# Tracking of the attention-score gathers in the attention stage: completion semaphores, issue order and waits

A Trainium2 kernel in raw Bass, reviewed for correctness before it was run.

## The reference

~~~python
import numpy as np
import jax
import jax.numpy as jnp
def _softmax(x, axis=-1):
    return jax.nn.softmax(x, axis=axis)
def _gelu(x):
    return jax.nn.gelu(x, approximate=True)
def _silu(x):
    return jax.nn.silu(x)
def _sigmoid(x):
    return jax.nn.sigmoid(x)
def _layernorm(x, axis=-1, eps=1e-05):
    m = jnp.mean(x, axis=axis, keepdims=True)
    v = jnp.var(x, axis=axis, keepdims=True)
    return (x - m) / jnp.sqrt(v + eps)
def _scatter_add(tgt, idx, src, axis=0):
    return tgt.at[idx].add(src)
def _segment_sum(src, seg, n):
    return jax.ops.segment_sum(src, seg, n)
kernel_name = 'mk_gnn_ffn_d2_gnn_r8_13be2c'
def setup_inputs(seed: int=0):
    np.random.seed(seed)
    _w = jnp.asarray
    def _rec_inputs():
        import jax
        import jax.numpy as jnp
        _gk = jax.random.key(seed)
        x = -0.0003019 + 1 * jax.random.normal(jax.random.fold_in(_gk, 1), (2500, 1024), jnp.float32)
        src = jax.random.randint(jax.random.fold_in(_gk, 2), (40000,), 0, 2500, jnp.int32)
        dst = jnp.minimum((2500 * jax.random.uniform(jax.random.fold_in(_gk, 3), (40000,)) ** 2.0).astype(jnp.int32), 19999)
        _o = jnp.argsort(dst, stable=True)
        src = src[_o]
        dst = dst[_o]
        edge_weight = jax.random.uniform(jax.random.fold_in(_gk, 12), (40000,), jnp.float32, 0.0, 0.999998)
        return (x, src, dst, edge_weight)
    x, src, dst, edge_weight = _rec_inputs()
    def _L0_gnn_setup():
        import jax, jax.numpy as jnp
        import numpy as np
        N_NODES = 2500
        N_EDGES = 40000
        F_IN = 1024
        F_OUT = 1024
        key = jax.random.key(seed)
        k1, k2, k3, k4, k5 = jax.random.split(key, 5)
        x = jax.random.normal(k1, (N_NODES, F_IN), dtype=jnp.float32)
        std = 1.0 / np.sqrt(F_OUT)
        W = jax.random.uniform(k2, (F_IN, F_OUT), minval=-std, maxval=std, dtype=jnp.float32)
        edge_w = jax.random.uniform(k3, (N_EDGES,), dtype=jnp.float32)
        src = jax.random.randint(k4, (N_EDGES,), 0, N_NODES, dtype=jnp.int32)
        dst = jax.random.randint(k5, (N_EDGES,), 0, N_NODES, dtype=jnp.int32)
        return {'x': x, 'W': W, 'edge_w': edge_w, 'src': src, 'dst': dst}
    _L0_gnn_all = _L0_gnn_setup()
    _L0_gnn_in = {k: v for k, v in _L0_gnn_all.items() if k in ('W',)}
    del _L0_gnn_all
    def _L0_ffn_setup():
        import jax, jax.numpy as jnp
        import numpy as np
        LN_EPS = 1e-05
        def layer_norm(x, g, b):
            mu = jnp.mean(x, axis=-1, keepdims=True)
            var = jnp.mean(jnp.square(x - mu), axis=-1, keepdims=True)
            return (x - mu) * jax.lax.rsqrt(var + LN_EPS) * g + b
        def ternary_quant(w):
            scale = 1.0 / jnp.clip(jnp.mean(jnp.abs(w)), 1e-05)
            wq = jnp.clip(jnp.round(w * scale), -1.0, 1.0) / scale
            return w + jax.lax.stop_gradient(wq - w)
        key = jax.random.key(seed)
        ks = jax.random.split(key, 3)
        dim, hidden = (1024, 512)
        B, S = (8, 1024)
        x = jax.random.normal(ks[0], (B, S, dim), dtype=jnp.float32)
        w1 = jax.random.normal(ks[1], (hidden, dim), dtype=jnp.float32) * 0.02
        w2 = jax.random.normal(ks[2], (dim, hidden), dtype=jnp.float32) * 0.02
        return {'x': x, 'ln1_g': jnp.ones((dim,), jnp.float32), 'ln1_b': jnp.zeros((dim,), jnp.float32), 'w1': w1, 'b1': jnp.zeros((hidden,), jnp.float32), 'ln2_g': jnp.ones((hidden,), jnp.float32), 'ln2_b': jnp.zeros((hidden,), jnp.float32), 'w2': w2, 'b2': jnp.zeros((dim,), jnp.float32)}
    _L0_ffn_all = _L0_ffn_setup()
    _L0_ffn_in = {k: v for k, v in _L0_ffn_all.items() if k in ('ln1_g', 'ln1_b', 'w1', 'b1', 'ln2_g', 'ln2_b', 'w2', 'b2')}
    del _L0_ffn_all
    def _L1_gnn_setup():
        import jax, jax.numpy as jnp
        import numpy as np
        N, IN_FEAT, OUT_FEAT, HEADS, E = (2500, 1024, 256, 4, 40000)
        NEG_SLOPE = 0.2
        key = jax.random.key(seed)
        k1, k2, k3, k4, k5, k6 = jax.random.split(key, 6)
        h = jax.random.normal(k1, (N, IN_FEAT), dtype=jnp.float32)
        src = jax.random.randint(k2, (E,), 0, N, dtype=jnp.int32)
        dst = jax.random.randint(k3, (E,), 0, N, dtype=jnp.int32)
        W = jax.random.normal(k4, (HEADS, IN_FEAT, OUT_FEAT), dtype=jnp.float32) * (1.0 / np.sqrt(IN_FEAT))
        a_l = jax.random.normal(k5, (HEADS, OUT_FEAT), dtype=jnp.float32) * (1.0 / np.sqrt(OUT_FEAT))
        a_r = jax.random.normal(k6, (HEADS, OUT_FEAT), dtype=jnp.float32) * (1.0 / np.sqrt(OUT_FEAT))
        return {'h': h, 'W': W, 'a_l': a_l, 'a_r': a_r, 'src': src, 'dst': dst}
    _L1_gnn_all = _L1_gnn_setup()
    _L1_gnn_in = {k: v for k, v in _L1_gnn_all.items() if k in ('W', 'a_l', 'a_r')}
    del _L1_gnn_all
    def _L1_ffn_setup():
        import jax, jax.numpy as jnp
        import numpy as np
        D = 1024
        H = 256
        E = 8
        TOP_K = 2
        N_SHARED = 1
        B, S = (2, 1024)
        key = jax.random.key(seed)
        ks = jax.random.split(key, 12)
        sc = 0.02
        return {'hidden': jax.random.normal(ks[0], (B, S, D), jnp.float32), 'router_w': jax.random.normal(ks[1], (D, E), jnp.float32) * sc, 'router_b': jnp.zeros((E,), jnp.float32), 'sw1': jax.random.normal(ks[2], (D, H), jnp.float32) * sc, 'sb1': jnp.zeros((H,), jnp.float32), 'sw2': jax.random.normal(ks[3], (H, D), jnp.float32) * sc, 'sb2': jnp.zeros((D,), jnp.float32), 'rw1': jax.random.normal(ks[4], (E, D, H), jnp.float32) * sc, 'rb1': jnp.zeros((E, H), jnp.float32), 'rw2': jax.random.normal(ks[5], (E, H, D), jnp.float32) * sc, 'rb2': jnp.zeros((E, D), jnp.float32)}
    _L1_ffn_all = _L1_ffn_setup()
    _L1_ffn_in = {k: v for k, v in _L1_ffn_all.items() if k in ('router_w', 'router_b', 'sw1', 'sb1', 'sw2', 'sb2', 'rw1', 'rb1', 'rw2', 'rb2')}
    del _L1_ffn_all
    return {'x': x, 'src': src, 'dst': dst, 'edge_weight': edge_weight, 'L0_gnn_W': _L0_gnn_in['W'], 'L0_ffn_ln1_g': _L0_ffn_in['ln1_g'], 'L0_ffn_ln1_b': _L0_ffn_in['ln1_b'], 'L0_ffn_w1': _L0_ffn_in['w1'], 'L0_ffn_b1': _L0_ffn_in['b1'], 'L0_ffn_ln2_g': _L0_ffn_in['ln2_g'], 'L0_ffn_ln2_b': _L0_ffn_in['ln2_b'], 'L0_ffn_w2': _L0_ffn_in['w2'], 'L0_ffn_b2': _L0_ffn_in['b2'], 'L1_gnn_W': _L1_gnn_in['W'], 'L1_gnn_a_l': _L1_gnn_in['a_l'], 'L1_gnn_a_r': _L1_gnn_in['a_r'], 'L1_ffn_router_w': _L1_ffn_in['router_w'], 'L1_ffn_router_b': _L1_ffn_in['router_b'], 'L1_ffn_sw1': _L1_ffn_in['sw1'], 'L1_ffn_sb1': _L1_ffn_in['sb1'], 'L1_ffn_sw2': _L1_ffn_in['sw2'], 'L1_ffn_sb2': _L1_ffn_in['sb2'], 'L1_ffn_rw1': _L1_ffn_in['rw1'], 'L1_ffn_rb1': _L1_ffn_in['rb1'], 'L1_ffn_rw2': _L1_ffn_in['rw2'], 'L1_ffn_rb2': _L1_ffn_in['rb2']}
def reference(x, src, dst, edge_weight, L0_gnn_W, L0_ffn_ln1_g, L0_ffn_ln1_b, L0_ffn_w1, L0_ffn_b1, L0_ffn_ln2_g, L0_ffn_ln2_b, L0_ffn_w2, L0_ffn_b2, L1_gnn_W, L1_gnn_a_l, L1_gnn_a_r, L1_ffn_router_w, L1_ffn_router_b, L1_ffn_sw1, L1_ffn_sb1, L1_ffn_sw2, L1_ffn_sb2, L1_ffn_rw1, L1_ffn_rb1, L1_ffn_rw2, L1_ffn_rb2):
    import jax
    import jax.numpy as jnp
    def _L0_gnn_ref(x, W, edge_w, src, dst):
        import jax, jax.numpy as jnp
        import numpy as np
        N_NODES = 2500
        N_EDGES = 40000
        F_IN = 1024
        F_OUT = 1024
        support = jnp.matmul(x, W)
        messages = support[src] * edge_w[:, None]
        out = jax.ops.segment_sum(messages, dst, num_segments=N_NODES)
        return out
    def _L0_ffn_ref(x, ln1_g, ln1_b, w1, b1, ln2_g, ln2_b, w2, b2):
        import jax, jax.numpy as jnp
        import numpy as np
        LN_EPS = 1e-05
        def layer_norm(x, g, b):
            mu = jnp.mean(x, axis=-1, keepdims=True)
            var = jnp.mean(jnp.square(x - mu), axis=-1, keepdims=True)
            return (x - mu) * jax.lax.rsqrt(var + LN_EPS) * g + b
        def ternary_quant(w):
            scale = 1.0 / jnp.clip(jnp.mean(jnp.abs(w)), 1e-05)
            wq = jnp.clip(jnp.round(w * scale), -1.0, 1.0) / scale
            return w + jax.lax.stop_gradient(wq - w)
        h = layer_norm(x, ln1_g, ln1_b)
        h = jnp.einsum('bsd,hd->bsh', h, ternary_quant(w1)) + b1
        h = jax.nn.gelu(h, approximate=False)
        h = layer_norm(h, ln2_g, ln2_b)
        out = jnp.einsum('bsh,dh->bsd', h, ternary_quant(w2)) + b2
        return out
    def _L1_gnn_ref(h, W, a_l, a_r, src, dst):
        import jax, jax.numpy as jnp
        import numpy as np
        N, IN_FEAT, OUT_FEAT, HEADS, E = (2500, 1024, 256, 4, 40000)
        NEG_SLOPE = 0.2
        z = jnp.einsum('ni,hif->nhf', h, W)
        el = jnp.einsum('nhf,hf->nh', z, a_l)
        er = jnp.einsum('nhf,hf->nh', z, a_r)
        e = jax.nn.leaky_relu(el[src] + er[dst], NEG_SLOPE)
        m = jax.ops.segment_max(e, dst, num_segments=N)
        ex = jnp.exp(e - m[dst])
        s = jax.ops.segment_sum(ex, dst, num_segments=N)
        alpha = ex / s[dst]
        out = jax.ops.segment_sum(alpha[:, :, None] * z[src], dst, num_segments=N)
        return out.reshape(N, HEADS * OUT_FEAT)
    def _L1_ffn_ref(hidden, router_w, router_b, sw1, sb1, sw2, sb2, rw1, rb1, rw2, rb2):
        import jax, jax.numpy as jnp
        import numpy as np
        D = 1024
        H = 256
        E = 8
        TOP_K = 2
        N_SHARED = 1
        B, S = (2, 1024)
        b, s, d = hidden.shape
        T = b * s
        flat = hidden.reshape(T, d)
        router_logits = flat @ router_w + router_b
        router_probs = jax.nn.softmax(router_logits, axis=-1)
        topk_probs, topk_idx = jax.lax.top_k(router_probs, TOP_K)
        weights = jnp.zeros_like(router_probs).at[jnp.arange(T)[:, None], topk_idx].add(topk_probs)
        sh = jax.nn.gelu(flat @ sw1 + sb1, approximate=False)
        shared_out = (sh @ sw2 + sb2) / N_SHARED
        h1 = jax.nn.gelu(jnp.einsum('td,edh->teh', flat, rw1) + rb1[None], approximate=False)
        expert_out = jnp.einsum('teh,ehd->ted', h1, rw2) + rb2[None]
        mixed = jnp.einsum('ted,te->td', expert_out, weights)
        return (shared_out + mixed).reshape(b, s, d)
    x = x + _L0_gnn_ref(_layernorm(x, axis=-1), L0_gnn_W, edge_weight, src, dst)
    x = x + _L0_ffn_ref(_layernorm(x, axis=-1)[None], L0_ffn_ln1_g, L0_ffn_ln1_b, L0_ffn_w1, L0_ffn_b1, L0_ffn_ln2_g, L0_ffn_ln2_b, L0_ffn_w2, L0_ffn_b2)[0]
    x = x + _L1_gnn_ref(_layernorm(x, axis=-1), L1_gnn_W, L1_gnn_a_l, L1_gnn_a_r, src, dst)
    x = x + _L1_ffn_ref(_layernorm(x, axis=-1)[None], L1_ffn_router_w, L1_ffn_router_b, L1_ffn_sw1, L1_ffn_sb1, L1_ffn_sw2, L1_ffn_sb2, L1_ffn_rw1, L1_ffn_rb1, L1_ffn_rw2, L1_ffn_rb2)[0]
    return x
_drawn_inputs = setup_inputs
def setup_inputs(seed=0):
    import zlib
    import numpy as np
    out = dict(_drawn_inputs(seed))
    spreads = {'L0_ffn_ln1_g': (1.0, 0.2),
     'L0_ffn_ln1_b': (0.0, 0.476),
     'L0_ffn_b1': (0.0, 0.1),
     'L0_ffn_ln2_g': (1.0, 0.2),
     'L0_ffn_ln2_b': (0.0, 0.383),
     'L0_ffn_b2': (0.0, 0.1),
     'L1_ffn_router_b': (0.0, 0.8),
     'L1_ffn_sb1': (0.0, 0.729),
     'L1_ffn_sb2': (0.0, 0.1),
     'L1_ffn_rb1': (0.0, 0.8),
     'L1_ffn_rb2': (0.0, 0.422)}
    factors = {}
    for name, (base, spread) in spreads.items():
        noise = np.random.default_rng([zlib.crc32(name.encode()), seed]).standard_normal(out[name].shape)
        drawn = base * np.exp(spread * noise) if base else spread * noise
        out[name] = jnp.asarray(drawn.astype(out[name].dtype))
    for name, factor in factors.items():
        out[name] = (out[name] * factor).astype(out[name].dtype)
    return out
~~~

## The kernel before

This version passed the check below.

Parts that the change does not touch are left out, as marked.

~~~python
from contextlib import ExitStack
import concourse.bass as bass
from concourse import mybir
F32 = mybir.dt.float32
F32R = mybir.dt.float32r
BF16 = mybir.dt.bfloat16
I32 = mybir.dt.int32
U32 = mybir.dt.uint32
ALU = mybir.AluOpType
ACT = mybir.ActivationFunctionType
AX = mybir.AxisListType
P = 128
N_NODES = 2500
N_EDGES = 40000
D = 1024
KD = D // P
HALF = 512
EPS = 1e-5
NT = -(-N_NODES // P)
LAST = N_NODES - (NT - 1) * P
NPAD = NT * P
EP, EC = 125, 320
GT = 2
NG = (N_EDGES + NT * (GT * P - 1)) // (GT * P)
NE = NG * GT
LISTS = 4
HID = 512
KH = HID // P
HEADS = 4
HF = D // HEADS
SLOPE = 0.2
BIG = 1e30
FAR = 1e6
NATIVE = 3
AHEAD = 4
EXPERTS = 8
EH = 256
TOPK = 2
NPAIR = NT * TOPK
PG = (N_NODES * TOPK + EXPERTS * (GT * P - 1)) // (GT * P)
PG += PG % 2
PT = PG * GT
BATCH = 16
BATCHES = (BATCH,) * (NE // BATCH - 1) + (BATCH // 2, BATCH // 2)
NB = len(BATCHES)
BATCH_AT = tuple(sum(BATCHES[:b]) for b in range(NB))
BATCH_OF = tuple(b for b in range(NB) for _ in range(BATCHES[b]))
SPLIT_BEFORE = {max(0, at - 7): b for b, at in enumerate(BATCH_AT)}
TURN_BEFORE = {max(0, at - 5): b for b, at in enumerate(BATCH_AT)}
COPY_BEFORE = {max(0, at - 4): b for b, at in enumerate(BATCH_AT)}
PRODUCTS = 6 * KD
Z_FIRST = 80
FIRST_NORM = ((0, 3, 0), (3, 7, 2), (7, 13, 6), (13, 20, 12))
FIRST_STATS = {0: (3, 4), 1: (5, 6), 2: (7, 8), 3: (9, 10), 4: (11,), 5: (12,), 6: (13, 14), 7: (15,), 8: (16,),
               9: (17,), 10: (18,), 11: (19,)}
SECOND_NORM = ((0, 10, 16), (10, 20, 26))
PLACED = 124
SCATTERED = EC - PLACED
RING = 6
RANK_STEPS = ((0, 4), (4, 11), (11, NT))
FIRST_PLACED = 3
SORT_STEPS = NT + 3
LAST_PLACED = 26
class Named(dict):
    __getattr__ = dict.__getitem__
class Steps:
    def __init__(self, eng, sem):
        self.eng, self.sem, self.n = eng, sem, 0
    def done(self, ins):
        ins.then_inc(self.sem, 1)
        self.n = self.n + 1
    def link(self, ins):
        self.done(ins)
        self.eng.wait_ge(self.sem, self.n)
def at_least(eng, sem, value):
    if not isinstance(value, int) or value > 0:
        eng.wait_ge(sem, value)
class Item:
    def __init__(self, j, unroll, off):
        self.j, self.unroll, self.off = j, unroll, off
        self.i = j * unroll + off
    def buf(self, count):
        return self.off % count
    def turn(self, count):
        return self.j * (self.unroll // count) + self.off // count
def in_steps(eng, count, unroll, body, steps=None, per_step=0, lead=1):
    turns = count // unroll
    assert turns * unroll == count
    def step(j, b, first, last):
        def item(lag):
            if (first and b < lag) or (last and b >= lag):
                return None
            return Item(j, unroll, b - lag)
        body(item, b)
    for j in range(lead):
        for b in range(unroll):
            step(j, b, j == 0, False)
    entry = steps.n if steps else 0
    with eng.Fori(lead, turns - 1) as j:
        if steps:
            steps.n = entry + (j - lead) * (unroll * per_step)
        for b in range(unroll):
            step(j, b, False, False)
    if steps:
        steps.n = entry + (turns - 1 - lead) * unroll * per_step
    for b in range(unroll):
        step(turns - 1, b, False, False)
    for b in range(unroll):
        step(turns, b, False, True)
class Alloc:
    def __init__(self, nc, ctx):
        self.nc, self.ctx, self.sems = nc, ctx, []
        ctx.callback(self.end)
    def end(self):
        if self.sems:
            self.nc.clear_and_free_semaphores(self.sems)
            self.nc.all_engine_barrier()
    def sb(self, name, shape, dt=F32):
        return self.ctx.enter_context(self.nc.sbuf_tensor(name, shape, dt))
    def psum(self, name, shape, dt=F32):
        return self.ctx.enter_context(self.nc.psum_tensor(name, shape, dt))
    def sem(self, name):
        self.sems.append(self.nc.alloc_semaphore(name))
        return self.sems[-1]
def split_products(pe, out, lefts, rights, chunks, start=True, stop=True):
    for k in range(chunks):
        (lh, ll), (rh, rl) = lefts(k), rights(k)
        for n, (x, y) in enumerate(((lh, rh), (lh, rl), (ll, rh))):
            mm = pe.matmul(out, x, y, start=start and k == 0 and n == 0, stop=stop and k == chunks - 1 and n == 2)
    return mm
def stage_sort_and_project(nc, g):
    with ExitStack() as ctx:
        a = Alloc(nc, ctx)
        sb, sem = a.sb, a.sem
        tile_bytes = 4 * D
        w_hi = nc.alloc_sbuf_tensor_at("w0_hi", [P, KD, D], F32R, offset=g.x_at)
        w_lo = nc.alloc_sbuf_tensor_at("w0_lo", [P, KD, D], F32R, offset=g.x_at + KD * tile_bytes)
        w_raw = nc.alloc_sbuf_tensor_at("w0_raw", [P, KD, D], F32, offset=g.x_at + KD * tile_bytes)
        hi = nc.alloc_sbuf_tensor_at("z0_hi", [P, 2, KD, P], F32R, offset=g.x_at + 2 * KD * tile_bytes)
        lo = nc.alloc_sbuf_tensor_at("z0_lo", [P, 2, KD, P], F32R, offset=g.x_at + (2 * KD + 2) * tile_bytes)
        x_ring, xn, zout, raw = (sb(n, [P, 2, D]) for n in ("z0_x", "z0_xn", "z0_zout", "raw"))
        stats, mv = sb("z0_stats", [P, 2, 2, 6]), sb("z0_mv", [P, 2, 2])
        std, rstd, nmr = (sb(f"z0_{n}", [P, 2]) for n in ("std", "rstd", "nmr"))
        dst_i, bucket_i = sb("dst_i", [P, EC], I32), sb("bucket_i", [P, EC], I32)
# ... lines 145 to 192 left out
        SUMS, QUANTS, SCORES = 0, 8, 16
# ... lines 194 to 662 left out
def stage_first_ffn(nc, g):
    with ExitStack() as ctx:
# ... lines 665 to 691 left out
        STEPS = 2 * NT + 6
# ... lines 693 to 878 left out
                        scales(first, end, mv, std, rstd, nmr, rstd_ready)
                for k, (first, end, at) in enumerate(SECOND_NORM):
                    if at == s:
                        dve.wait_ge(std2_ready, k + 1)
                        scales(first, end, mv2, std2, rstd2, nmr2, rstd2_ready)
                if s == 0:
                    shift_in_parts()
                    dve.wait_ge(bias_summed, 1)
                    v.scalar_tensor_tensor(out=b1[:], in0=h1[:, 0, :], scalar=g.unit[:, 0:1], in1=b1[:], op0=ALU.mult,
                                           op1=ALU.add).then_inc(bias_ready, 1)
                if s == 2:
                    dve.wait_ge(bias_summed, 2)
                    dve.wait_ge(late_in, 32)
                    v.scalar_tensor_tensor(out=b2, in0=h2[:, 0].rearrange("p h n -> p (h n)"), scalar=g.unit[:, 1:2],
                                           in1=b2, op0=ALU.mult, op1=ALU.add).then_inc(bias_ready, 1)
                if s > 3:
                    low(s)
                n = tile_of(s, 3)
                if n is not None:
                    dve.wait_ge(h1_ready, n + 1)
                    if n == 0:
                        dve.wait_ge(bias_ready, 1)
                    v.scalar_tensor_tensor(out=hidden[:, n, :], in0=h1[:, n % 2, :], scalar=g.unit[:, 0:1], in1=b1[:],
                                           op0=ALU.mult, op1=ALU.add).then_inc(pre_ready, 1)
                n = tile_of(s, 5)
                if n is not None:
                    dve.wait_ge(hidden_ready, n + 1)
                    at_least(dve, mv2_ready, n - 1)
                    st.link(v.bn_stats(stats2[:, n % 2, 0, :], hidden[:, n, :]))
                    v.bn_aggr(mv2[:, n, :], stats2[:, n % 2, 0, :]).then_inc(mv2_ready, 1)
                for n in FIRST_STATS.get(s, ()):
                    first_stats(n)
                n = tile_of(s, 2, 1)
                if n is not None:
                    dve.wait_ge(hi2_ready, n + 1)
                    v.tensor_tensor(lo2[:, n % 2].rearrange("p k n -> p (k n)"), turned[:, n % 2, :],
                                    hi2[:, n % 2].bitcast(F32).rearrange("p k n -> p (k n)"), ALU.subtract).then_inc(lo2_ready, 1)
                n = tile_of(s, 4, 1)
                if n is not None:
                    dve.wait_ge(h2_ready, n + 1)
                    dve.wait_ge(shifted, n + 1)
                    v.scalar_tensor_tensor(out=g.x_all[:, n, :], in0=h2[:, n % 2].rearrange("p h n -> p (h n)"),
                                           scalar=g.unit[:, 1:2], in1=g.x_all[:, n, :], op0=ALU.mult,
                                           op1=ALU.add).then_inc(x_ready, 1)
                n = tile_of(s, 5, 1)
                if n is not None:
                    dve.wait_ge(x_ready, n + 1)
                    at_least(dve, x_mv_ready, n - 1)
                    st.done(v.bn_stats(stats3[:, n % 2, 0, :], g.x_all[:, n, 0:HALF]))
                    st.link(v.bn_stats(stats3[:, n % 2, 1, :], g.x_all[:, n, HALF:D]))
                    v.bn_aggr(g.node_mv[:, n, :], stats3[:, n % 2]).then_inc(x_mv_ready, 1)
def attention_turns():
    left = NT * PRODUCTS - Z_FIRST
    spread = NE - BATCHES[-1]
    done = Z_FIRST
    yield None, range(0, Z_FIRST)
    for n in range(NE):
        upto = Z_FIRST + min(left, left * (n + 1) // spread)
        yield n, range(done, upto)
        done = upto
def stage_attention(nc, g):
    with ExitStack() as ctx:
        a = Alloc(nc, ctx)
        sb = lambda n, s, dt=F32: a.sb(f"t_{n}", s, dt)
        sem = lambda n: a.sem(f"t_{n}")
        high_at = nc.sbuf_base
        w_hi = sb("w_hi", [P, KD, D], F32R)
        low_at = nc.sbuf_base
        w_lo = sb("w_lo", [P, KD, D], F32R)
        w_raw = nc.alloc_sbuf_tensor_at("t_w_raw", [P, KD, D], F32, offset=low_at)
        pair_bytes = 2 * 4 * KD * GT * P
        pair_hi = nc.alloc_sbuf_tensor_at("t_pair_hi", [P, 2, KD, GT * P], F32R, offset=high_at)
        pair_lo = nc.alloc_sbuf_tensor_at("t_pair_lo", [P, 2, KD, GT * P], F32R, offset=high_at + pair_bytes)
        zout = sb("zout", [P, 2, D])
        hi, lo = sb("hi", [P, 2, KD, P], F32R), sb("lo", [P, 2, KD, P], F32R)
        std, rstd, nmr = (sb(n, [P, NT]) for n in ("std", "rstd", "nmr"))
        minus_place = sb("minus_place", [P, NE])
        apart = sb("apart", [P, 8, P], F32R)
        never = sb("never", [P, HEADS, P], F32R)
        pick = sb("pick", [P, BATCH], F32R)
        el_parts = sb("el_parts", [P, 2, HEADS, 2, BATCH], F32R)
        el_rows = sb("el_rows", [P, 2, HEADS * P], F32R)
        largest, by_node = sb("largest", [P, 2, HEADS]), sb("by_node", [P, NT, HEADS])
        turned, z = a.psum("t_turned", [P, 2, HALF]), a.psum("t_z", [P, 2, HALF])
        masked, row_bank = a.psum("t_masked", [P, 3, HALF]), a.psum("t_row_bank", [P, HALF])
        PAIRS, SC = NT // GT, 4 * HEADS
        BLOCKS = tuple((n, min(P, NE - n)) for n in range(0, NE, P))
        place_turned = sb("place_turned", [P, len(BLOCKS), P], BF16)
        far = sb("far", [P, BATCH])
        score_rows = zout[0:SC, :, 0:GT * P]
        w_in = [sem(f"w_in{k}") for k in range(KD // 2)]
        xn_even, xn_odd = sem("xn_even"), sem("xn_odd")
        el_in = [sem(f"el_in{b}") for b in range(NB)]
        stored = [sem(f"stored{k}") for k in range(2)]
        (w_high, w_low, std_ready, rstd_ready, turned_back, scores_done, turned_ready, hi_ready, lo_ready, scores_ready,
         scores_kept, el_stored, apart_ready, pick_ready, parts_ready, rows_turned, rows_ready, masked_ready,
         taken, z_ready, z_kept, v_done, places_turned, places_kept, places_stored) = (sem(n) for n in (
             "w_high w_low std_ready rstd_ready turned_back scores_done turned_ready hi_ready lo_ready scores_ready "
             "scores_kept el_stored apart_ready pick_ready parts_ready rows_turned rows_ready masked_ready "
             "taken z_ready z_kept v_done places_turned places_kept places_stored").split())
        w_rows = g.W1.rearrange("h (c p) f -> c p h f", p=P)
        by_flat = by_node[:].rearrange("p t h -> p (t h)")
        def bank_of(count):
            return z if count < NT and count % 2 else turned
        block = ctx.enter_context(nc.Block())
        @block.sync
        def _(sp):
            for c in range(KD):
                sp.dma_start(w_raw[:, c, :].rearrange("p (h f) -> p h f", h=HEADS), w_rows[c]).then_inc(w_in[c // 2], 16)
            sp.wait_ge(places_kept, len(BLOCKS))
            for k, (n, count) in enumerate(BLOCKS):
                sp.dma_start(g.place_rows[n:n + count, :], place_turned[0:count, k, :]).then_inc(places_stored, 16)
            sp.wait_ge(scores_done, 1)
            sp.dma_start(g.el.rearrange("(t p) h -> p t h", p=P), g.scores[:, :, 0:HEADS]).then_inc(el_stored, 16)
            for t in range(NT):
                sp.wait_ge(z_kept, 2 * t + 2)
                sp.dma_start(g.z1[t * P:(t + 1) * P, :], zout[:, t % 2, :]).then_inc(stored[t % 2], 16)
            for k in range(2):
                sp.wait_ge(stored[k], 16 * (NT // 2))
            sp.wait_ge(places_stored, 16 * len(BLOCKS))
        @block.gpsimd
        def _(pool):
            q = nc.gpsimd
            pool.wait_ge(el_stored, 16)
            for n in range(NE):
                q.indirect_dma_start(
                    out=g.edge_el[:, n, :], out_offset=None, in_=g.el,
                    in_offset=bass.IndirectOffsetOnAxis(ap=g.src[:, n:n + 1], axis=0),
                ).then_inc(el_in[BATCH_OF[n]], 16)
        @block.tensor
        def _(pe):
            t = nc.tensor
            def turn_tile(n, count):
                if count < NT:
                    pe.wait_ge((xn_even, xn_odd)[n % 2], n // 2 + 1)
                at_least(pe, lo_ready, count if count >= NT else count - 1)
                bank = bank_of(count)
                for c in range(KD):
                    tr = t.transpose(bank[:, c // 4, (c % 4) * P:(c % 4 + 1) * P],
                                     g.x_all[:, n, c * P:(c + 1) * P], g.ident[:])
                tr.then_inc(turned_ready, 1)
            def score_pair(i):
                k = i % 2
                pe.wait_ge(hi_ready, GT * (i + 1))
                pe.wait_ge(lo_ready, GT * (i + 1))
                at_least(pe, scores_kept, i - 1)
                for c in range(KD):
                    for m, part in enumerate((pair_hi, pair_lo)):
                        mm = t.matmul(masked[0:SC, k, 0:GT * P], g.att[:, c, :], part[:, k, c, :],
                                      start=c == 0 and m == 0, stop=c == KD - 1 and m == 1)
                mm.then_inc(scores_ready, 1)
            def turn_scores(i):
                pe.wait_ge(scores_kept, i + 1)
                pe.wait_ge(places_kept, len(BLOCKS))
                for q in range(GT):
                    n = GT * i + q
                    tr = t.transpose(row_bank[:, n * SC:(n + 1) * SC], score_rows[:, i % 2, q * P:(q + 1) * P],
                                     g.ident[0:SC, 0:SC])
                tr.then_inc(turned_back, 1)
            for k, (n, count) in enumerate(BLOCKS):
                tr = t.transpose(row_bank[0:count, k * P:(k + 1) * P], g.place[:, n:n + count], g.ident[:])
            tr.then_inc(places_turned, 1)
            for i in range(PAIRS + 2):
                if i < PAIRS:
                    turn_tile(GT * i, GT * i)
                    turn_tile(GT * i + 1, GT * i + 1)
                if 1 <= i <= PAIRS:
                    score_pair(i - 1)
                if i >= 2:
                    turn_scores(i - 2)
            def z_product(j):
                n, h, c, part = j // PRODUCTS, j // (PRODUCTS // 2) % 2, j // 3 % KD, j % 3
                k = n % 2
                if j % PRODUCTS == 0:
                    pe.wait_ge(hi_ready, NT + n + 1)
                    pe.wait_ge(lo_ready, NT + n + 1)
                if j % (PRODUCTS // 2) == 0:
                    at_least(pe, z_kept, 2 * n + h - 1)
                if n == 0 and h == 0 and part == 0:
                    pe.wait_ge(w_high, c // 2 + 1)
                    pe.wait_ge(w_low, c + 1)
                left, right = ((hi, w_hi), (hi, w_lo), (lo, w_hi))[part]
                mm = t.matmul(z[:, h, :], left[:, k, c, :], right[:, c, h * HALF:(h + 1) * HALF],
                              start=c == 0 and part == 0, stop=c == KD - 1 and part == 2)
                if (j + 1) % (PRODUCTS // 2) == 0:
                    mm.then_inc(z_ready, 1)
                if j % PRODUCTS == PRODUCTS // 2 and n + 1 < NT:
                    turn_tile(n + 1, NT + n + 1)
            def turn_rows(b):
                pe.wait_ge(parts_ready, b + 1)
                at_least(pe, rows_ready, b)
                for h in range(HEADS):
                    tr = t.transpose(row_bank[0:2 * BATCH, h * P:(h + 1) * P],
                                     el_parts[:, b % 2, h].bitcast(F32).rearrange("p a n -> p (a n)"), g.ident[:])
                tr.then_inc(rows_turned, 1)
            def mask_chunk(n):
                b = BATCH_OF[n]
                if n == BATCH_AT[b]:
                    pe.wait_ge(rows_ready, b + 1)
                pe.wait_ge(apart_ready, n + 1)
                at_least(pe, taken, n - 2)
                t.matmul(masked[:, n % 3, :], apart[:, n % 8, :], never[:].rearrange("p h n -> p (h n)"),
                         start=True, stop=False)
                t.matmul(masked[:, n % 3, :], pick[:, n - BATCH_AT[b]:n - BATCH_AT[b] + 1].to_broadcast([P, P]), el_rows[:, b % 2, :], start=False, stop=True).then_inc(masked_ready, 1)
            turn_tile(0, NT)
            pe.wait_ge(scores_done, 1)
            for n, products in attention_turns():
                if n == 0:
                    pe.wait_ge(pick_ready, 1)
                if n is not None:
                    if n in TURN_BEFORE:
                        turn_rows(TURN_BEFORE[n])
                    mask_chunk(n)
                for j in products:
                    z_product(j)
        @block.scalar
        def _(act):
            s = nc.scalar
            def high(n, count):
                act.wait_ge(turned_ready, count + 1)
                if count < NT:
# ... lines 1100 to 1121 left out
                act.wait_ge(w_in[k], 32)
                s.copy(w_hi[:, 2 * k:2 * k + 2, :], w_raw[:, 2 * k:2 * k + 2, :]).then_inc(w_high, 1)
            def keep(j):
                n, h = j // PRODUCTS, j // (PRODUCTS // 2) % 2
                act.wait_ge(z_ready, 2 * n + h + 1)
                at_least(act, stored[n % 2], 16 * (n // 2))
                s.copy(zout[:, n % 2, h * HALF:(h + 1) * HALF], z[:, h, :]).then_inc(z_kept, 1)
            def set_apart(n):
                at_least(act, masked_ready, n - 7)
                s.activation(apart[:, n % 8, :], g.iota1[:], ACT.Square,
                             bias=minus_place[:, n:n + 1]).then_inc(apart_ready, 1)
            def rows(b):
                act.wait_ge(rows_turned, b + 1)
                at_least(act, masked_ready, BATCH_AT[b - 1] if b else 0)
                s.copy(el_rows[0:2 * BATCH, b % 2, :], row_bank[0:2 * BATCH, :]).then_inc(rows_ready, 1)
            act.wait_ge(pick_ready, 1)
            ahead = 5
            for n, products in attention_turns():
                if n is None:
                    for i in range(ahead):
                        set_apart(i)
                else:
                    if n in COPY_BEFORE:
                        rows(COPY_BEFORE[n])
                    if n + ahead < NE:
                        set_apart(n + ahead)
                for j in products:
                    if j % PRODUCTS == PRODUCTS // 2 and j // PRODUCTS + 1 < NT:
                        high(j // PRODUCTS + 1, NT + j // PRODUCTS + 1)
                    if (j + 1) % (PRODUCTS // 2) == 0:
                        keep(j)
        @block.vector
        def _(dve):
            v = nc.vector
            st = Steps(dve, v_done)
            def low(n, count):
                dve.wait_ge(hi_ready, count + 1)
                if count < NT:
                    tokens = slice(n % GT * P, (n % GT + 1) * P)
                    at_least(dve, scores_ready, n // GT - 1)
                    v.tensor_tensor(pair_lo[:, n // GT % 2, :, tokens], bank_of(count)[:].rearrange("p h (c n) -> p (h c) n", n=P),
                                    pair_hi[:, n // GT % 2, :, tokens].bitcast(F32), ALU.subtract).then_inc(lo_ready, 1)
                    return
                v.tensor_tensor(lo[:, n % 2].rearrange("p k n -> p (k n)"), bank_of(count)[:].rearrange("p h n -> p (h n)"),
                                hi[:, n % 2].bitcast(F32).rearrange("p k n -> p (k n)"), ALU.subtract).then_inc(lo_ready, 1)
            dve.wait_ge(std_ready, 1)
            st.link(v.reciprocal(rstd[:], std[:]))
            v.scalar_tensor_tensor(out=nmr[:], in0=g.node_mv[:, :, 0], scalar=-1.0, in1=rstd[:], op0=ALU.mult,
                                   op1=ALU.mult).then_inc(rstd_ready, 1)
            def normed(n):
                v.tensor_scalar(g.x_all[:, n, :], g.x_all[:, n, :], rstd[:, n:n + 1], nmr[:, n:n + 1], ALU.mult,
                                ALU.add).then_inc(xn_even, 1)
            def keep_scores(i):
                dve.wait_ge(scores_ready, i + 1)
                at_least(dve, turned_back, i - 1)
                v.tensor_copy(score_rows[:, i % 2, :], masked[0:SC, i % 2, 0:GT * P]).then_inc(scores_kept, 1)
            dve.wait_ge(rstd_ready, 1)
            normed(0)
            dve.wait_ge(places_turned, 1)
            for k, (n, count) in enumerate(BLOCKS):
                v.tensor_copy(place_turned[0:count, k, :], row_bank[0:count, k * P:(k + 1) * P]).then_inc(places_kept, 1)
            for i in range(PAIRS):
                low(GT * i, GT * i)
                if i + 1 < PAIRS:
                    normed(GT * (i + 1))
                low(GT * i + 1, GT * i + 1)
                if i:
                    keep_scores(i - 1)
            keep_scores(PAIRS - 1)
            dve.wait_ge(turned_back, PAIRS)
            back = row_bank[:, 0:NT * SC].rearrange("p (t s) -> p t s", t=NT)
            st.link(v.tensor_copy(g.scores[:], back[:, :, 0:2 * HEADS]))
            v.tensor_tensor(g.scores[:], g.scores[:], back[:, :, 2 * HEADS:SC], ALU.add).then_inc(scores_done, 1)
            for c in range(KD):
                if c == 1:
                    low(0, NT)
                dve.wait_ge(w_high, c // 2 + 1)
                dve.wait_ge(w_in[c // 2], 32)
                v.tensor_tensor(w_lo[:, c, :], w_raw[:, c, :], w_hi[:, c, :].bitcast(F32), ALU.subtract).then_inc(w_low, 1)
            v.tensor_scalar(minus_place[:], g.place[:], -1.0, None, ALU.mult)
            v.memset(by_node[:], -BIG)
            v.memset(g.sums[:], 0.0)
            v.tensor_tensor(pick[:], g.ident[:, 0:BATCH], g.ident[:, BATCH:2 * BATCH], ALU.add)
            for k in range(2):
                v.tensor_scalar(el_rows[:, k, :].rearrange("p (h n) -> p h n", h=HEADS),
                                g.ident[:].unsqueeze(1).to_broadcast([P, HEADS, P]), 0.0, None, ALU.mult)
            v.tensor_scalar(never[:, 0, :], g.ident[:], -BIG, None, ALU.mult)
            for h in range(1, HEADS):
                ins = v.tensor_scalar(never[:, h, :], g.ident[:], -BIG, None, ALU.mult)
            ins.then_inc(pick_ready, 1)
            def parts(b):
                size = BATCHES[b]
                dve.wait_ge(el_in[b], 16 * size)
                at_least(dve, rows_turned, b - 1)
                chunks = slice(BATCH_AT[b], BATCH_AT[b] + size)
                edges = g.edge_el[:, chunks, :]
                whole = edges.rearrange("p n h -> p h n")
                st.link(v.tensor_scalar(far[:, 0:size], g.place[:, chunks], 0.0, -FAR, ALU.is_equal, ALU.mult))
                st.link(v.tensor_tensor(edges, edges, far[:, 0:size].unsqueeze(2).to_broadcast([P, size, HEADS]), ALU.add))
                st.link(v.tensor_copy(el_parts[:, b % 2, :, 0, 0:size], whole))
                v.tensor_tensor(el_parts[:, b % 2, :, 1, 0:size], whole, el_parts[:, b % 2, :, 0, 0:size].bitcast(F32),
                                ALU.subtract).then_inc(parts_ready, 1)
            def take(n):
                dve.wait_ge(masked_ready, n + 1)
                q = n % GT
                v.tensor_reduce(largest[:, q, :], masked[:, n % 3, :].rearrange("p (h n) -> p h n", h=HEADS), AX.X,
                                ALU.max).then_inc(taken, 1)
                if q == GT - 1:
                    tile = dve.value_load(g.ntile[0:1, n // GT:n // GT + 1], min_val=0, max_val=NT - 1)
                    to = by_flat[:, bass.ds(tile * HEADS, HEADS)]
                    dve.wait_ge(taken, n + 1)
                    for i in range(GT):
                        st.link(v.tensor_tensor(to, to, largest[:, i, :], ALU.max))
            for n, products in attention_turns():
                if n is not None:
                    if n in SPLIT_BEFORE:
                        parts(SPLIT_BEFORE[n])
                    take(n)
                for j in products:
                    if j % PRODUCTS == PRODUCTS // 2:
                        m = j // PRODUCTS
                        if m + 1 < NT:
                            low(m + 1, NT + m + 1)
                        dve.wait_ge(turned_ready, min(NT + m + 2, 2 * NT))
                        v.memset(g.x_all[:, m, :], 0.0)
            er, shift = g.scores[:, :, HEADS:2 * HEADS], by_node[:]
            st.link(v.tensor_tensor(shift, shift, er, ALU.add))
            v.scalar_tensor_tensor(out=g.scores[:, :, 0:HEADS], in0=shift, scalar=SLOPE, in1=shift, op0=ALU.mult,
                                   op1=ALU.max)
def stage_second_graph(nc, g):
    with ExitStack() as ctx:
        a = Alloc(nc, ctx)
        r = Named(
            rows=a.sb("g1_rows", [P, 4 * GT, D]),
            gathered=[a.sem(f"g1_gathered{k}") for k in range(4 * GT)],
            **{s: a.sem(f"g1_{s}") for s in ("multiplied", "pace")})
        goes = a.sb("g1_goes", [P, 4, GT, P], F32R)
        comes = a.sb("g1_comes", [P, 2, GT, P], F32R)
        place_of = a.sb("g1_place_of", [P, 2, AHEAD * GT * P], BF16)
        apart = a.sb("g1_apart", [P, 2, GT * P])
        lanes, minus_lane, one = a.sb("g1_lanes", [P, P]), a.sb("g1_minus_lane", [P, 1]), a.sb("g1_one", [P, 1])
        parts = a.sb("g1_parts", [P, NT, 2, 2 * HEADS], F32R)
        node = a.sb("g1_node", [P, 4, 2, 2 * HEADS], F32R)
        factor = a.sb("g1_factor", [P, 4, GT, HEADS])
        of_node, score = a.sb("g1_of_node", [P, GT, 2 * HEADS]), a.sb("g1_score", [P, GT, HEADS])
        share = a.sb("g1_share", [P, 2, HEADS + 1, P])
        scaled_hi, scaled_lo = a.sb("g1_scaled_hi", [P, 2, D], F32R), a.sb("g1_scaled_lo", [P, 2, D], F32R)
        of_edge_bank = a.psum("g1_of_edge", [P, HALF])
        of_edge = of_edge_bank[:, 0:GT * 4 * HEADS].rearrange("p (q n) -> p q n", q=GT)
        place_in = [a.sem(f"g1_place_in{k}") for k in range(2)]
        sums, totals = a.psum("g1_sums", [P, 2, 2, HALF]), a.psum("g1_totals", [P, 2, HALF])
        (parts_ready, goes_ready, apart_ready, comes_ready, node_ready, of_edge_ready, score_ready, factor_ready,
         share_v, share_a, scaled_ready, split_ready, added, v_done) = (
            a.sem(f"g1_{n}") for n in (
                "parts_ready", "goes_ready", "apart_ready", "comes_ready", "node_ready", "of_edge_ready",
                "score_ready", "factor_ready", "share_v", "share_a", "scaled_ready",
                "split_ready", "added", "v_done"))
        flat = g.x_all[:].rearrange("p t d -> p (t d)")
        totals_flat = g.sums[:].rearrange("p t h -> p (t h)")
        parts_flat = parts[:].rearrange("p t a h -> p (t a h)")
        block = ctx.enter_context(nc.Block())
        @block.sync
        def _(sp):
            for j in range(NG // AHEAD):
                at_least(sp, comes_ready, AHEAD * (j - 1))
                rows = g.place_rows[j * AHEAD * GT:(j + 1) * AHEAD * GT, :].rearrange("n p -> (n p)")
                sp.dma_start(place_of[:, j % 2, :], rows.partition_broadcast(P)).then_inc(place_in[j % 2], 16)
        @block.gpsimd
        def _(pool):
            gather_groups(nc, pool, r, g, g.z1)
        @block.scalar
        def _(act):
            s = nc.scalar
            act.wait_ge(parts_ready, 1)
            def body(item, b):
                it = item(0)
                if it:
                    k, m, at = it.buf(4), it.buf(2), it.off % AHEAD * GT * P
                    act.wait_ge(place_in[it.off // AHEAD], (it.j + 1) * 16)
                    s.activation(apart[:, m, :], place_of[:, it.off // AHEAD, at:at + GT * P], ACT.Square,
                                 bias=minus_lane[:, 0:1]).then_inc(apart_ready, 1)
                    at_least(act, of_edge_ready, it.i - 3)
                    act.sem_inc(r.pace, 1)
                    tile = act.value_load(g.ntile[0:1, bass.ds(it.i, 1)], min_val=0, max_val=NT - 1)
                    s.copy(node[:, k].rearrange("p a h -> p (a h)"),
# ... lines 1307 to 1466 left out
def stage_shared_expert(nc, g):
    with ExitStack() as ctx:
# ... lines 1469 to 1486 left out
        PAIRS = NT // GT
# ... lines 1488 to 1494 left out
        STEPS = PAIRS + 3
# ... lines 1496 to 1729 left out
def stage_route(nc, g):
    with ExitStack() as ctx:
# ... lines 1732 to 1734 left out
        NEAR = 2 * GT
        SPARE = EXPERTS * NEAR
        ALL = NPAIR + SPARE
# ... lines 1738 to 1769 left out
        STEP = 8
        PAIR_STEPS = NPAIR // STEP
        ORDER = (0, *range(PAIR_STEPS, ALL // STEP), *range(1, PAIR_STEPS))
# ... lines 1773 to 1943 left out
def stage_experts(nc, g):
    with ExitStack() as ctx:
# ... lines 1946 to 1964 left out
        PART = KD // 2
# ... lines 1966 to 2159 left out
def build(nc, x, src, dst, edge_weight, W0, ln1_g, ln1_b, w1, b1, ln2_g, ln2_b, w2, b2, W1, a_l, a_r,
          router_w, router_b, sw1, sb1, sw2, sb2, rw1, rb1, rw2, rb2, out):
    def scratch(name, shape):
        return nc.dram_tensor(name, shape, F32, kind="Internal").ap()
    g = Named(
# ... lines 2165 to 2169 left out
        place_rows=nc.dram_tensor("place_rows", [NE, P], BF16, kind="Internal").ap(),
        x2=scratch("x2_rows", [NPAD, D]), xn3=scratch("xn3_rows", [NPAD, D]),
    )
    with ExitStack() as ctx:
# ... lines 2174 to 2200 left out
        with nc.sbuf_tensor("x_all", [P, NT, D], F32) as x_all:
# ... lines 2202 to 2209 left out
        with nc.sbuf_tensor("raw1_all", [P, EXPERTS * KD * EH], F32) as raw1_all:
# ... lines 2211 to 2213 left out
_INS = ['x', 'src', 'dst', 'edge_weight', 'L0_gnn_W', 'L0_ffn_ln1_g', 'L0_ffn_ln1_b', 'L0_ffn_w1', 'L0_ffn_b1', 'L0_ffn_ln2_g', 'L0_ffn_ln2_b', 'L0_ffn_w2', 'L0_ffn_b2', 'L1_gnn_W', 'L1_gnn_a_l', 'L1_gnn_a_r', 'L1_ffn_router_w', 'L1_ffn_router_b', 'L1_ffn_sw1', 'L1_ffn_sb1', 'L1_ffn_sw2', 'L1_ffn_sb2', 'L1_ffn_rw1', 'L1_ffn_rb1', 'L1_ffn_rw2', 'L1_ffn_rb2']
_OUTS = [((2500, 1024), 'float32')]
def kernel(**inputs):
# ... lines 2217 to 2222 left out
    for name in _INS:
        a = _np.ascontiguousarray(inputs[name])
        arrays[f"in_{name}_dram"] = a
        args.append(nc.dram_tensor(f"in_{name}_dram", a.shape, _mybir.dt.from_np(a.dtype), kind="ExternalInput").ap())
    for i, (shape, dtype) in enumerate(_OUTS):
        dt = _mybir.dt.from_np(_np.dtype(dtype))
        args.append(nc.dram_tensor(f"out_{i}_dram", shape, dt, kind="ExternalOutput").ap())
# ... lines 2230 to 2234 left out
~~~

## The change

The attention stage gathers one row of `g.el` per edge slot, 352 indirect DMAs in all, and used one completion semaphore per batch, 23 of them. The change replaces these with a ring of two semaphores that alternate by chunk number. Before each gather the Pool queue waits until the previous gather on the same semaphore has landed, so each semaphore has one transfer in flight. The Vector engine then waits for both running totals before it splits a batch.

~~~diff
--- before.py
+++ after.py
@@ -48,8 +48,9 @@
 SPLIT_BEFORE = {max(0, at - 7): b for b, at in enumerate(BATCH_AT)}
 TURN_BEFORE = {max(0, at - 5): b for b, at in enumerate(BATCH_AT)}
 COPY_BEFORE = {max(0, at - 4): b for b, at in enumerate(BATCH_AT)}
 PRODUCTS = 6 * KD
+EL_RING = 2
 Z_FIRST = 80
 FIRST_NORM = ((0, 3, 0), (3, 7, 2), (7, 13, 6), (13, 20, 12))
 FIRST_STATS = {0: (3, 4), 1: (5, 6), 2: (7, 8), 3: (9, 10), 4: (11,), 5: (12,), 6: (13, 14), 7: (15,), 8: (16,),
                9: (17,), 10: (18,), 11: (19,)}
@@ -967,9 +968,9 @@
         far = sb("far", [P, BATCH])
         score_rows = zout[0:SC, :, 0:GT * P]
         w_in = [sem(f"w_in{k}") for k in range(KD // 2)]
         xn_even, xn_odd = sem("xn_even"), sem("xn_odd")
-        el_in = [sem(f"el_in{b}") for b in range(NB)]
+        el_in = [sem(f"el_in{k}") for k in range(EL_RING)]
         stored = [sem(f"stored{k}") for k in range(2)]
         (w_high, w_low, std_ready, rstd_ready, turned_back, scores_done, turned_ready, hi_ready, lo_ready, scores_ready,
          scores_kept, el_stored, apart_ready, pick_ready, parts_ready, rows_turned, rows_ready, masked_ready,
          taken, z_ready, z_kept, v_done, places_turned, places_kept, places_stored) = (sem(n) for n in (
@@ -1000,12 +1001,13 @@
         def _(pool):
             q = nc.gpsimd
             pool.wait_ge(el_stored, 16)
             for n in range(NE):
+                at_least(pool, el_in[n % EL_RING], n // EL_RING * 16)
                 q.indirect_dma_start(
                     out=g.edge_el[:, n, :], out_offset=None, in_=g.el,
                     in_offset=bass.IndirectOffsetOnAxis(ap=g.src[:, n:n + 1], axis=0),
-                ).then_inc(el_in[BATCH_OF[n]], 16)
+                ).then_inc(el_in[n % EL_RING], 16)
         @block.tensor
         def _(pe):
             t = nc.tensor
             def turn_tile(n, count):
@@ -1210,9 +1212,10 @@
                 ins = v.tensor_scalar(never[:, h, :], g.ident[:], -BIG, None, ALU.mult)
             ins.then_inc(pick_ready, 1)
             def parts(b):
                 size = BATCHES[b]
-                dve.wait_ge(el_in[b], 16 * size)
+                for k in range(EL_RING):
+                    dve.wait_ge(el_in[k], (BATCH_AT[b] + size) // EL_RING * 16)
                 at_least(dve, rows_turned, b - 1)
                 chunks = slice(BATCH_AT[b], BATCH_AT[b] + size)
                 edges = g.edge_el[:, chunks, :]
                 whole = edges.rearrange("p n h -> p h n")
~~~

## The check

The check is the build for the chip, then a run in the instruction-level simulator with its race detector on. The run must end, and the outputs must be finite and agree with the reference within bounds. The ways it can end:

A. it passes
B. a data race: two accesses to the same memory (SBUF, PSUM or DRAM) that nothing orders, a PSUM bank conflict among them
C. a semaphore race: a wait that different increments can meet, or an increment or clear that is not ordered with a wait and can change what the wait sees
D. deadlock or hang: instructions wait on each other for ever, whether the build finds the cycle, the simulator stops, or the run times out
E. NaN or inf turns up in an output or on the way
F. wrong values: finite, but they differ from the reference by more than the check allows
G. a read of memory that was never written or still holds another tile's data, or an access out of bounds
H. the build refuses the kernel: no space, an operand or instruction that the hardware rules do not allow, or a check of the builder such as low-precision accumulation
I. the chip stops the program with an error

## The review, before the run

**Counts.** `NG = (40000 + 20*255)//256 = 176`, so `NE = 352`. `BATCHES` is 21 batches of 16 and two of 8, which sums to 352. Every batch end is a multiple of 8 and therefore even. Chunks below an even `end` divide equally between the two semaphores, `end/2` each. The wait `(BATCH_AT[b] + size) // EL_RING * 16` is then exactly the total that those gathers post. Batch 0 waits for 128 on each, batch 20 for 2688, and the last two for 2752 and 2816. The last value equals 176 gathers of 16, so no wait asks for more than arrives.

**Meaning of a total.** The Trainium skill's DMA page warns that two transfers in flight on one semaphore can meet a wait with partial increments from the later one. Here `at_least(pool, el_in[n % EL_RING], n // EL_RING * 16)` stands before each gather. For n = 0 and 1 the value is 0 and no wait is issued. For n = 2 it is 16 on `el_in[0]`, for n = 3 it is 16 on `el_in[1]`, and for n = 351 it is 2800 on `el_in[1]`. Each equals the sum of all earlier gathers on that semaphore. Increments to one semaphore are thus strictly ordered, and a value of at least 16·m means that m particular gathers have landed.

**`g.edge_el`.** Gather n writes `g.edge_el[:, n, :]`, a slot no other gather touches. `parts(b)` reads and rewrites `g.edge_el[:, chunks, :]` only after both waits. The newest even and odd chunks of the batch are covered directly, and older ones through the Pool's own waits. Pool may run ahead into later chunks, which are disjoint columns. No slot is reused within the stage.

**Source order.** `pool.wait_ge(el_stored, 16)` still precedes the first gather, so the store of `g.scores` into `g.el` has landed. This is unchanged.

**Deadlock.** Pool's new waits depend only on its own earlier DMAs. Those need `el_stored`, which comes from `scores_done` before the Vector engine enters `parts`. Pool has no other work in this block and waits for nothing produced after `parts`, so no cycle closes. The gathers run at most two at a time and may delay the `SPLIT_BEFORE` points. Tensor and Scalar then wait on `parts_ready` and `rows_turned` as before. This costs time only.

**Semaphore end of life.** The final `parts(22)` waits for 2816 on both semaphores, so every increment has been observed by the Vector engine before the block ends. `Alloc.end` clears them after that. No gather can post after the clear.

**Semaphore magnitude.** A single count now reaches 2816, where the old per-batch count stopped at 256. Nothing shown sets a limit near this. The ring of eight `gathered` semaphores in the second graph would reach about 704 if it follows the same convention.

**Other uses.** `BATCH_OF` is still used by `mask_chunk` and remains defined. `EL_RING` is defined at module level before use. In the visible code no reader indexes `el_in` by batch any more. The hidden lines of this stage sit in the Scalar block, between `high` and the weight copies, where `el_in` has no evident role.

**Numerics, shapes, PSUM.** No operand, dtype, bank or tile changes. `el_parts` and `far` keep their guards, `at_least(dve, rows_turned, b - 1)` and the `st.link` chain. No new memory is read, so uninitialised reads and NaN do not arise from this change.

**Least trusted place.** The shared-semaphore totals in `parts` deserve the least trust, since they are sound only because of the Pool wait before each gather and because every batch end is even. Both hold by the numbers above.

Chances: A 93%, B 1.5%, C 2%, D 1.5%, E 0.3%, F 0.5%, G 0.3%, H 0.7%, I 0.2%.

Forecast: A

## The result

The version passed the check. It also gave the right result on a Trainium2 chip.

## An earlier try

An earlier version of this change failed with a semaphore race:

~~~text
SemaphoreRace: Pool (I-9179) waits for semaphore $107 t_el_in0 >= 16, which can be met by Pool (I-9173) (incremented it to 16) and also by Pool (I-9176) (incremented it to 32): on hardware the wait may pass after either.
~~~

From that version to this one:

~~~diff
--- before.py
+++ after.py
@@ -43,18 +43,19 @@
 BATCH = 16
 BATCHES = (BATCH,) * (NE // BATCH - 1) + (BATCH // 2, BATCH // 2)
 NB = len(BATCHES)
 BATCH_AT = tuple(sum(BATCHES[:b]) for b in range(NB))
 BATCH_OF = tuple(b for b in range(NB) for _ in range(BATCHES[b]))
 SPLIT_BEFORE = {max(0, at - 7): b for b, at in enumerate(BATCH_AT)}
 TURN_BEFORE = {max(0, at - 5): b for b, at in enumerate(BATCH_AT)}
 COPY_BEFORE = {max(0, at - 4): b for b, at in enumerate(BATCH_AT)}
 PRODUCTS = 6 * KD
+EL_RING = 2
 Z_FIRST = 80
 FIRST_NORM = ((0, 3, 0), (3, 7, 2), (7, 13, 6), (13, 20, 12))
 FIRST_STATS = {0: (3, 4), 1: (5, 6), 2: (7, 8), 3: (9, 10), 4: (11,), 5: (12,), 6: (13, 14), 7: (15,), 8: (16,),
                9: (17,), 10: (18,), 11: (19,)}
 SECOND_NORM = ((0, 10, 16), (10, 20, 26))
 PLACED = 124
 SCATTERED = EC - PLACED
 RING = 6
 RANK_STEPS = ((0, 4), (4, 11), (11, NT))
@@ -962,19 +963,19 @@
         turned, z = a.psum("t_turned", [P, 2, HALF]), a.psum("t_z", [P, 2, HALF])
         masked, row_bank = a.psum("t_masked", [P, 3, HALF]), a.psum("t_row_bank", [P, HALF])
         PAIRS, SC = NT // GT, 4 * HEADS
         BLOCKS = tuple((n, min(P, NE - n)) for n in range(0, NE, P))
         place_turned = sb("place_turned", [P, len(BLOCKS), P], BF16)
         far = sb("far", [P, BATCH])
         score_rows = zout[0:SC, :, 0:GT * P]
         w_in = [sem(f"w_in{k}") for k in range(KD // 2)]
         xn_even, xn_odd = sem("xn_even"), sem("xn_odd")
-        el_in = [sem(f"el_in{b}") for b in range(NB)]
+        el_in = [sem(f"el_in{k}") for k in range(EL_RING)]
         stored = [sem(f"stored{k}") for k in range(2)]
         (w_high, w_low, std_ready, rstd_ready, turned_back, scores_done, turned_ready, hi_ready, lo_ready, scores_ready,
          scores_kept, el_stored, apart_ready, pick_ready, parts_ready, rows_turned, rows_ready, masked_ready,
          taken, z_ready, z_kept, v_done, places_turned, places_kept, places_stored) = (sem(n) for n in (
              "w_high w_low std_ready rstd_ready turned_back scores_done turned_ready hi_ready lo_ready scores_ready "
              "scores_kept el_stored apart_ready pick_ready parts_ready rows_turned rows_ready masked_ready "
              "taken z_ready z_kept v_done places_turned places_kept places_stored").split())
         w_rows = g.W1.rearrange("h (c p) f -> c p h f", p=P)
         by_flat = by_node[:].rearrange("p t h -> p (t h)")
@@ -995,25 +996,23 @@
                 sp.dma_start(g.z1[t * P:(t + 1) * P, :], zout[:, t % 2, :]).then_inc(stored[t % 2], 16)
             for k in range(2):
                 sp.wait_ge(stored[k], 16 * (NT // 2))
             sp.wait_ge(places_stored, 16 * len(BLOCKS))
         @block.gpsimd
         def _(pool):
             q = nc.gpsimd
             pool.wait_ge(el_stored, 16)
             for n in range(NE):
-                if n >= 2:
-                    b = BATCH_OF[n - 2]
-                    pool.wait_ge(el_in[b], 16 * (n - 1 - BATCH_AT[b]))
+                at_least(pool, el_in[n % EL_RING], n // EL_RING * 16)
                 q.indirect_dma_start(
                     out=g.edge_el[:, n, :], out_offset=None, in_=g.el,
                     in_offset=bass.IndirectOffsetOnAxis(ap=g.src[:, n:n + 1], axis=0),
-                ).then_inc(el_in[BATCH_OF[n]], 16)
+                ).then_inc(el_in[n % EL_RING], 16)
         @block.tensor
         def _(pe):
             t = nc.tensor
             def turn_tile(n, count):
                 if count < NT:
                     pe.wait_ge((xn_even, xn_odd)[n % 2], n // 2 + 1)
                 at_least(pe, lo_ready, count if count >= NT else count - 1)
                 bank = bank_of(count)
                 for c in range(KD):
@@ -1208,19 +1207,20 @@
             for k in range(2):
                 v.tensor_scalar(el_rows[:, k, :].rearrange("p (h n) -> p h n", h=HEADS),
                                 g.ident[:].unsqueeze(1).to_broadcast([P, HEADS, P]), 0.0, None, ALU.mult)
             v.tensor_scalar(never[:, 0, :], g.ident[:], -BIG, None, ALU.mult)
             for h in range(1, HEADS):
                 ins = v.tensor_scalar(never[:, h, :], g.ident[:], -BIG, None, ALU.mult)
             ins.then_inc(pick_ready, 1)
             def parts(b):
                 size = BATCHES[b]
-                dve.wait_ge(el_in[b], 16 * size)
+                for k in range(EL_RING):
+                    dve.wait_ge(el_in[k], (BATCH_AT[b] + size) // EL_RING * 16)
                 at_least(dve, rows_turned, b - 1)
                 chunks = slice(BATCH_AT[b], BATCH_AT[b] + size)
                 edges = g.edge_el[:, chunks, :]
                 whole = edges.rearrange("p n h -> p h n")
                 st.link(v.tensor_scalar(far[:, 0:size], g.place[:, chunks], 0.0, -FAR, ALU.is_equal, ALU.mult))
                 st.link(v.tensor_tensor(edges, edges, far[:, 0:size].unsqueeze(2).to_broadcast([P, size, HEADS]), ALU.add))
                 st.link(v.tensor_copy(el_parts[:, b % 2, :, 0, 0:size], whole))
                 v.tensor_tensor(el_parts[:, b % 2, :, 1, 0:size], whole, el_parts[:, b % 2, :, 0, 0:size].bitcast(F32),
                                 ALU.subtract).then_inc(parts_ready, 1)
~~~

## Which parts matter

Each of these was run through the same check:

- the change without its part at lines 971 to 971 (from `el_in = [sem(f"el_in{b}") for b in range(NB)]`) of the kernel before: passed the check
- the change without its part at lines 1007 to 1007 (from `).then_inc(el_in[BATCH_OF[n]], 16)`) of the kernel before: was refused by the build ("IndexError: list index out of range /   line 2233, in kernel: build(nc, *args) /   line 2209, in build: stage_attention(nc, g)")
- the change without its part at lines 1214 to 1214 (from `dve.wait_ge(el_in[b], 16 * size)`) of the kernel before: was refused by the build ("IndexError: list index out of range /   line 2208, in build: stage_attention(nc, g) /   line 1155, in stage_attention: @block.vector")

## Why

**The gather semaphores.** The riskiest point is two gathers in flight on one semaphore. The Pool loop runs `at_least(pool, el_in[n % EL_RING], n // EL_RING * 16)` before each gather. At n = 0 and 1 the value is 0 and no wait is emitted. At n = 2 it is 16 on `el_in[0]`, and at that point only gather 0 has been issued on that semaphore. At n = 3 it is 16 on `el_in[1]`, fed only by gather 1. In general the value equals everything earlier gathers on that semaphore post. Exactly one gather can therefore bring the count to it, and the next increment is issued only afterwards.

**The earlier try decides this.** It also kept two gathers in flight, but on the per-batch semaphore, with `pool.wait_ge(el_in[b], 16 * (n - 1 - BATCH_AT[b]))`. For batch 0 the value 16 arises only at n = 2. By then gathers 0 and 1 have both been issued on `el_in[0]`, and nothing orders one before the other. The detector reported this: the wait for 16 "can be met by Pool (I-9173) (incremented it to 16) and also by Pool (I-9176) (incremented it to 32)". The window of two was not at fault. The fault was that both members of the window shared a semaphore. Alternating by `n % EL_RING` separates them.

The kernel before also put up to 16 gathers in flight on one semaphore and passed. Its only wait, `dve.wait_ge(el_in[b], 16 * size)`, asked for the full total of that semaphore, so no subset of the gathers could meet it.

**The Vector engine's waits.** `parts(b)` waits on both semaphores for `(BATCH_AT[b] + size) // EL_RING * 16`. `NE` is 352: 21 batches of 16 and two of 8. Every batch end is even, so half of the chunks below it lie on each semaphore. The waits are 128 for batch 0, then 2688, 2752 and 2816 for the last three. For batch 0 the count of 128 on `el_in[0]` comes from gather 14. Gather 16 cannot be issued before it, because Pool waits for the same 128. An odd batch end would make the integer division round down and leave the newest even chunk uncovered, which would be an unordered read of `g.edge_el` (not run).

**Slots and end of life.** Each gather writes its own `g.edge_el[:, n, :]`, so Pool running ahead touches no columns of the batch being split. The last `parts` waits for 2816 on both semaphores, which is all 176 gathers on each, before `Alloc.end` clears them.

**Runs with a part left out.** Keeping the old list of 23 semaphores passed. The ring therefore rests on the index `n % EL_RING`, and the shorter list only releases 21 unused semaphores. Keeping the old increment or the old Vector wait was refused with "IndexError: list index out of range", since a batch index of 2 or more does not fit a list of two. These two show only that the edits belong together. They say nothing about ordering.

**Not settled.** No run leaves out the Pool wait. By the code, gathers of a later batch could then help to reach an earlier batch's total, and the expected result is a semaphore race (not run). No time was measured with at most two gathers in flight.

## On a chip

The version gave the right result on a Trainium2 chip, which a simulator pass alone would have left open. The Trainium skill's DMA page describes 16 separate +1 increments for a transfer issued from GpSimd, and stale data seen when two transfers in flight share a semaphore, and the Pool wait in the code keeps that from arising here. A right result on the chip does not by itself show that every order of completion was exercised.

## The review in hindsight

The forecast of A was right. The deciding step was the one under "Meaning of a total": each Pool wait equals "the sum of all earlier gathers on that semaphore", worked out for n = 2, 3 and 351. That property is the one the earlier try lacked, where gathers 0 and 1 shared `el_in[0]` and a wait for 16 stood behind them.

The parity check on batch ends closed the other way in which the Vector engine's waits could have fallen short. The review gave the least trust to the totals in `parts`, which rest on the Pool wait; the race of the earlier try was reported at a wait of Pool itself. The review's remark that `el_in` has no evident role in the hidden Scalar lines agrees with the pass: an index above 1 there would have stopped the build, as it did in two of the runs with a part left out.

## What to carry to other kernels

When several DMAs share a semaphore, check every wait against the transfers that may be in flight on it at that moment. Where nothing orders those transfers, a wait below the total that may have been issued by then can be met by the wrong transfer, as the earlier try showed. For a window of k transfers with a wait inside it, a safe form is that transfers in flight together use different semaphores, as this ring does by transfer number, and that each one's full running total is waited for before the next transfer on it is issued. When a consumer waits on such a ring in batches, check that the batch ends divide evenly over the ring.
